# A change to a kernel

A Trainium2 kernel in Tile. Each change is traced through the code before it is run; then its result is given, and at the end why.

## The inputs

The reference program's inputs, by name, type and shape:

~~~text
x: float32 [8, 512, 256]
ctx_1024: float32 [8, 512, 256]
mask_1x1xSxS2_ik0: int32 [1, 1, 512, 512]
g_xattn: float32 [1]
g_ffn: float32 [1]
L0_xattn_wq: float32 [256, 256]
L0_xattn_bq: float32 [256]
L0_xattn_wk: float32 [256, 256]
L0_xattn_bk: float32 [256]
L0_xattn_wv: float32 [256, 256]
L0_xattn_bv: float32 [256]
L0_xattn_wo: float32 [256, 256]
L0_xattn_bo: float32 [256]
L0_ffn_router_w: float32 [256, 8]
L0_ffn_router_b: float32 [8]
L0_ffn_expert_up: float32 [8, 1024, 256]
L0_ffn_expert_down: float32 [8, 256, 1024]
~~~

## The kernel

This version passes the check below.

~~~python
from collections import deque
from contextlib import ExitStack
import concourse.bass as bass
import concourse.tile as tile
from concourse import mybir
from concourse.masks import make_identity
from concourse._compat import with_exitstack
F32 = mybir.dt.float32
I32 = mybir.dt.int32
U32 = mybir.dt.uint32
AF = mybir.ActivationFunctionType
ALU = mybir.AluOpType
AX = mybir.AxisListType
PSUM = bass.MemoryType.PSUM
P = 128
B, S, D = 8, 512, 256
H, DH = 16, 16
E, FF = 8, 1024
DC = D // P
QT = S // P
FC = FF // P
EPS = 1e-5
NEG = -1e9
RSQRT_MAGIC = 1597463007.0
@with_exitstack
def flamingo_layer(ctx: ExitStack, tc: tile.TileContext, a: dict, out: bass.AP):
    nc = tc.nc
    const = ctx.enter_context(tc.tile_pool(name="const", bufs=1))
    keep = ctx.enter_context(tc.tile_pool(name="keep", bufs=1))
    wpool = ctx.enter_context(tc.tile_pool(name="experts", bufs=2))
    def fixed(shape, name, dtype=F32):
        return const.tile(shape, dtype, tag=name, name=name)
    xs = [keep.tile([P, QT, D], F32, tag=f"x{b}", name=f"x{b}") for b in range(B)]
    x2T = [keep.tile([P, DC, S], F32, tag=f"x2T{b}", name=f"x2T{b}") for b in range(B)]
    comb = [keep.tile([P, QT, E], F32, tag=f"comb{b}", name=f"comb{b}") for b in range(B)]
    def token_rows(ap, b):
        return ap[b * S : (b + 1) * S, :].rearrange("(t p) d -> p t d", p=P)
    def load_x(b):
        nc.sync.dma_start(out=xs[b], in_=token_rows(a["x"], b))
    experts = {}
    def load_expert(e):
        up = wpool.tile([P, DC, FF], F32, tag="up", name=f"up{e}")
        down = wpool.tile([P, FC, D], F32, tag="down", name=f"down{e}")
        nc.sync.dma_start(out=up, in_=a["upT"][e].rearrange("(c p) f -> p c f", p=P))
        nc.sync.dma_start(out=down, in_=a["downT"][e].rearrange("(c p) d -> p c d", p=P))
        experts[e] = (up, down)
    load_x(0)
    w = {}
    for n in ("wqT", "wkT", "wvT", "woT"):
        w[n] = fixed([P, DC, D], n)
    bq = fixed([P, DC], "bq")
    bk = fixed([P, DC], "bk")
    bv = fixed([P, D], "bv")
    bo = fixed([P, D], "bo")
    rw = fixed([P, DC, E], "rw")
    rb = fixed([P, E], "rb")
    gates = fixed([P, 2], "gates")
    tg = fixed([P, 2], "tg")
    def load_w(n):
        nc.sync.dma_start(out=w[n], in_=a[n].rearrange("(c p) d -> p c d", p=P))
    nc.gpsimd.dma_start(out=bq, in_=a["bq"])
    nc.gpsimd.dma_start(out=bk, in_=a["bk"])
    nc.gpsimd.dma_start(out=bv, in_=a["bv"].partition_broadcast(P))
    nc.gpsimd.dma_start(out=bo, in_=a["bo"].partition_broadcast(P))
    nc.gpsimd.dma_start(out=rb, in_=a["rb"].partition_broadcast(P))
    nc.gpsimd.dma_start(out=gates[:, 0:1], in_=a["g_xattn"].partition_broadcast(P))
    nc.gpsimd.dma_start(out=gates[:, 1:2], in_=a["g_ffn"].partition_broadcast(P))
    nc.gpsimd.dma_start(out=rw, in_=a["rw"].rearrange("(c p) e -> p c e", p=P))
    ident = fixed([P, P], "ident")
    make_identity(nc, ident)
    ones = fixed([P, P], "ones")
    nc.gpsimd.memset(ones, 1.0)
    iota_i = fixed([P, E], "iota_i", I32)
    nc.gpsimd.iota(iota_i, pattern=[[1, E]], base=0, channel_multiplier=0)
    iota = fixed([P, E], "iota")
    nc.vector.tensor_copy(iota, iota_i)
    nc.scalar.activation(tg, gates, AF.Tanh)
    half = fixed([P, 2], "half")
    ident_v = ident.rearrange("p (g r i) -> p g r i", r=2, i=DH)
    for r in range(2):
        nc.vector.tensor_reduce(half[:, r : r + 1], ident_v[:, :, r, :], AX.XY, ALU.add)
    nc.vector.tensor_scalar(half, half, 1.0 / DH**0.5, None, ALU.mult)
    negm = fixed([P, QT, S], "negm")
    qscale = fixed([P, 2, S], "qscale")
    with ExitStack() as att:
        pool = lambda name, bufs, **kw: att.enter_context(tc.tile_pool(name=name, bufs=bufs, **kw))
        p2 = pool("att2", 2)
        p4 = pool("att4", 3)
        small = pool("small", 4)
        ps_s = pool("ps_s", 3, space=PSUM)
        ps_g = pool("ps_g", 3, space=PSUM)
        ps_av = pool("ps_av", 2, space=PSUM)
        def bank(name):
            return ps_g.tile([P, 512], F32, tag="g", name=name)
        ctxs = {}
        def load_ctx(b):
            t = p2.tile([P, DC, S], F32, tag="ctxT", name=f"ctxT{b}")
            nc.sync.dma_start(out=t, in_=a["ctxT"][b].rearrange("(c p) s -> p c s", p=P))
            ctxs[b] = t
        load_w("wkT")
        load_ctx(0)
        load_w("wqT")
        mask_i = p2.tile([P, QT, S], I32, tag="q", name="mask_i")
        nc.sync.dma_start(out=mask_i, in_=a["mask"].rearrange("(t p) k -> p t k", p=P))
        load_w("wvT")
        load_w("woT")
        nc.vector.tensor_scalar(negm, mask_i, 0.0, NEG, ALU.is_equal, ALU.mult)
        some = fixed([P, QT], "some")
        nc.vector.tensor_reduce(some, negm, AX.X, ALU.max)
        nc.vector.tensor_scalar(some, some, NEG / 2, None, ALU.is_gt)
        some_ps = bank("some_ps")
        for t in range(QT):
            diag = small.tile([P, P], F32, tag="diag", name=f"diag{t}")
            nc.vector.tensor_scalar(diag, ident, some[:, t : t + 1], None, ALU.mult)
            nc.tensor.matmul(some_ps[:, t * P : (t + 1) * P], lhsT=ones, rhs=diag, start=True, stop=True)
        for r in range(2):
            nc.vector.tensor_scalar(qscale[:, r, :], some_ps, half[:, r : r + 1], None, ALU.mult)
        def layernorm_scale(b, which):
            nm = f"{which}_{b}"
            mv = small.tile([P, QT, 2], F32, tag="mv", name=f"mv_{nm}")
            for t in range(QT):
                st = small.tile([P, 6], F32, tag="st", name=f"st_{nm}_{t}")
                nc.vector.bn_stats(st, xs[b][:, t, :])
                nc.vector.bn_aggr(mv[:, t, :], st)
            v = small.tile([P, QT], F32, tag="var", name=f"var_{nm}")
            nc.vector.tensor_scalar(v, mv[:, :, 1], EPS, None, ALU.add)
            y = small.tile([P, QT], F32, tag="rstd", name=f"rstd_{nm}")
            nc.vector.tensor_scalar(y.bitcast(I32), v.bitcast(I32), -0.5, RSQRT_MAGIC, ALU.mult, ALU.add)
            for i in range(3):
                yy = small.tile([P, QT], F32, tag="yy", name=f"yy_{nm}_{i}")
                nc.vector.tensor_tensor(yy, y, y, ALU.mult)
                hv = small.tile([P, QT], F32, tag="hv", name=f"hv_{nm}_{i}")
                nc.vector.scalar_tensor_tensor(hv, yy, -0.5, v, ALU.mult, ALU.mult)
                y2 = small.tile([P, QT], F32, tag="rstd", name=f"rstd_{nm}_{i}")
                nc.vector.scalar_tensor_tensor(y2, hv, 1.5, y, ALU.add, ALU.mult)
                y = y2
            return mv, y
        def normalized_T(b, which, dst):
            said = {}
            def stats():
                said["mv"], said["rstd"] = layernorm_scale(b, which)
                said["xn"] = p2.tile([P, QT, D], F32, tag="xn", name=f"xn_{which}_{b}")
            def scale(t):
                nc.vector.tensor_scalar(
                    said["xn"][:, t, :], xs[b][:, t, :],
                    said["mv"][:, t, 0:1], said["rstd"][:, t : t + 1], ALU.subtract, ALU.mult,
                )
            def turn(c):
                ps = bank(f"xnT_ps_{which}_{b}_{c}")
                for t in range(QT):
                    nc.tensor.transpose(ps[:, t * P : (t + 1) * P], said["xn"][:, t, c * P : (c + 1) * P], ident)
                nc.scalar.copy(dst[:, c, :], ps)
            return (
                [stats]
                + [lambda t=t: scale(t) for t in range(QT)]
                + [lambda c=c: turn(c) for c in range(DC)]
            )
        qkv = {}
        def prepare(b):
            xnT = p2.tile([P, DC, S], F32, tag="xnT", name=f"xnT{b}")
            kT = p2.tile([P, DC, S], F32, tag="kT", name=f"kT{b}")
            q = p2.tile([P, 2, DC, S], F32, tag="q", name=f"q{b}")
            v = p2.tile([P, QT, D], F32, tag="v", name=f"v{b}")
            qkv[b] = (q, kT, v)
            ctxT = ctxs[b]
            def project(wt, src, c, name):
                ps = bank(f"{name}_ps_{b}_{c}")
                for dc in range(DC):
                    nc.tensor.matmul(
                        ps, lhsT=w[wt][:, dc, c * P : (c + 1) * P], rhs=src[:, dc, :],
                        start=(dc == 0), stop=(dc == DC - 1),
                    )
                return ps
            def keys(c):
                ps = project("wkT", ctxT, c, "k")
                nc.scalar.activation(kT[:, c, :], ps, AF.Identity, bias=bk[:, c : c + 1])
            def queries(c):
                ps = project("wqT", xnT, c, "q")
                for r in range(2):
                    nc.vector.scalar_tensor_tensor(
                        q[:, r, c, :], ps, bq[:, c : c + 1], qscale[:, r, :], ALU.add, ALU.mult
                    )
            def values(t):
                ps = bank(f"v_ps_{b}_{t}")
                for dc in range(DC):
                    nc.tensor.matmul(
                        ps[:, :D], lhsT=ctxT[:, dc, t * P : (t + 1) * P], rhs=w["wvT"][:, dc, :],
                        start=(dc == 0), stop=(dc == DC - 1),
                    )
                nc.vector.tensor_tensor(v[:, t, :], ps[:, :D], bv, ALU.add)
            return (
                [lambda c=c: keys(c) for c in range(DC)]
                + normalized_T(b, "a", xnT)
                + [lambda c=c: queries(c) for c in range(DC)]
                + [lambda t=t: values(t) for t in range(QT)]
            )
        def over_e(ap):
            return ap.unsqueeze(2).to_broadcast([P, QT, E])
        def over_t(ap):
            return ap.unsqueeze(1).to_broadcast([P, QT, E])
        def finish(b):
            def route():
                def t3(name, dtype=F32):
                    return small.tile([P, QT, E], dtype, tag=name, name=f"{name}{b}", bufs=2)
                def t2(name):
                    return small.tile([P, QT], F32, tag=name, name=f"{name}{b}", bufs=2)
                ps = bank(f"route_ps{b}")
                for t in range(QT):
                    for dc in range(DC):
                        nc.tensor.matmul(
                            ps[:, t * E : (t + 1) * E], lhsT=x2T[b][:, dc, t * P : (t + 1) * P], rhs=rw[:, dc, :],
                            start=(dc == 0), stop=(dc == DC - 1),
                        )
                lg = t3("lg")
                nc.vector.tensor_tensor(
                    lg, ps[:, : QT * E].rearrange("p (t e) -> p t e", e=E), over_t(rb), ALU.add
                )
                mx = t2("mx")
                nc.vector.tensor_reduce(mx, lg, AX.X, ALU.max)
                nc.vector.tensor_tensor(lg, lg, over_e(mx), ALU.subtract)
                pr = t3("pr")
                nc.scalar.activation(pr, lg, AF.Exp)
                sm = t2("sm")
                nc.vector.tensor_reduce(sm, pr, AX.X, ALU.add)
                rs = t2("rs")
                nc.vector.reciprocal(rs, sm)
                nc.vector.tensor_tensor(pr, pr, over_e(rs), ALU.mult)
                top = t3("top")
                idx = t3("idx", U32)
                for t in range(QT):
                    nc.vector.max(top[:, t, :], pr[:, t, :])
                    nc.vector.max_index(idx[:, t, :], top[:, t, :], pr[:, t, :])
                ix = t3("ix")
                nc.vector.tensor_copy(ix, idx)
                parts = []
                for i in range(2):
                    c = t3(f"pick{i}")
                    nc.vector.tensor_tensor(c, over_t(iota), over_e(ix[:, :, i]), ALU.is_equal)
                    nc.vector.tensor_tensor(c, c, over_e(top[:, :, i]), ALU.mult)
                    parts.append(c)
                nc.vector.tensor_tensor(comb[b], parts[0], parts[1], ALU.add)
                nc.vector.tensor_scalar(comb[b], comb[b], tg[:, 1:2], None, ALU.mult)
            return normalized_T(b, "f", x2T[b]) + [route]
        def scores(b, t, h, rowsum):
            q, kT, _ = qkv[b]
            c, j, r = h // 8, (h % 8) // 2, h % 2
            lo = 32 * j
            ps = ps_s.tile([P, S], F32, tag="s", name=f"s_{b}_{t}_{h}")
            nc.tensor.matmul(
                ps, lhsT=q[lo : lo + 32, r, c, t * P : (t + 1) * P], rhs=kT[lo : lo + 32, c, :],
                start=True, stop=True,
            )
            pe = p4.tile([P, S], F32, tag="pe", name=f"pe_{b}_{t}_{h}", bufs=5)
            nmax = small.tile([P, 1], F32, tag="nmax", name=f"nmax_{b}_{t}_{h}", bufs=6)
            nc.vector.tensor_tensor_reduce(
                pe, ps, negm[:, t, :], scale=-1.0, scalar=3.0e38, op0=ALU.add, op1=ALU.min, accum_out=nmax
            )
            nc.scalar.activation(pe, pe, AF.Exp, bias=nmax, scale=-1.0, accum_out=rowsum[:, h : h + 1])
            return pe
        def weigh(b, t, h, pe, av, on_scalar):
            _, _, v = qkv[b]
            ps = bank(f"pT_ps_{b}_{t}_{h}")
            for k in range(QT):
                nc.tensor.transpose(ps[:, k * P : (k + 1) * P], pe[:, k * P : (k + 1) * P], ident)
            pT = p4.tile([P, S], F32, tag="pT", name=f"pT_{b}_{t}_{h}")
            if on_scalar:
                nc.scalar.copy(pT, ps)
            else:
                nc.vector.tensor_copy(pT, ps)
            for k in range(QT):
                nc.tensor.matmul(
                    av[:, h * DH : (h + 1) * DH], lhsT=pT[:, k * P : (k + 1) * P],
                    rhs=v[:, k, h * DH : (h + 1) * DH], start=(k == 0), stop=(k == QT - 1),
                )
        def project_out(b, t, av, rowsum):
            said = {}
            def norm():
                rinv = small.tile([P, H], F32, tag="rinv", name=f"rinv_{b}_{t}")
                nc.vector.reciprocal(rinv, rowsum)
                o = p2.tile([P, H, DH], F32, tag="o", name=f"o_{b}_{t}")
                nc.vector.tensor_tensor(
                    o, av.rearrange("p (h d) -> p h d", d=DH), rinv.unsqueeze(2).to_broadcast([P, H, DH]), ALU.mult
                )
                said["o"] = o.rearrange("p h d -> p (h d)")
            def turn():
                ps = bank(f"oT_ps_{b}_{t}")
                for c in range(DC):
                    nc.tensor.transpose(ps[:, c * P : (c + 1) * P], said["o"][:, c * P : (c + 1) * P], ident)
                oT = p2.tile([P, DC, P], F32, tag="oT", name=f"oT_{b}_{t}")
                nc.scalar.copy(oT.rearrange("p c q -> p (c q)"), ps[:, :D])
                said["oT"] = oT
            def add():
                ps = bank(f"proj_ps_{b}_{t}")
                for c in range(DC):
                    nc.tensor.matmul(
                        ps[:, :D], lhsT=said["oT"][:, c, :], rhs=w["woT"][:, c, :],
                        start=(c == 0), stop=(c == DC - 1),
                    )
                y = p2.tile([P, D], F32, tag="y", name=f"y_{b}_{t}")
                nc.vector.tensor_tensor(y, ps[:, :D], bo, ALU.add)
                nc.vector.scalar_tensor_tensor(
                    xs[b][:, t, :], y, tg[:, 0:1], xs[b][:, t, :], ALU.mult, ALU.add
                )
            return [norm, turn, add]
        ORDER = [8 * c + 2 * j + r for c in range(2) for r in range(2) for j in range(4)]
        BEHIND = 2
        waiting = deque()
        steps = deque()
        def second_stage():
            args, last = waiting.popleft()
            weigh(*args)
            if last is not None:
                soon.extend(project_out(*last))
        soon = deque()
        for step in prepare(0):
            step()
        n = 0
        for b in range(B):
            if b + 1 < B:
                load_x(b + 1)
                load_ctx(b + 1)
            if b == 1:
                load_expert(0)
                load_expert(1)
            later = deque(prepare(b + 1)) if b + 1 < B else deque()
            for t in range(QT):
                rowsum = small.tile([P, H], F32, tag="rowsum", name=f"rowsum_{b}_{t}")
                av = ps_av.tile([P, D], F32, tag="av", name=f"av_{b}_{t}")
                for i, h in enumerate(ORDER):
                    pe = scores(b, t, h, rowsum)
                    last = (b, t, av, rowsum) if i == H - 1 else None
                    waiting.append(((b, t, h, pe, av, n % 2 == 0), last))
                    n += 1
                    if len(waiting) > BEHIND:
                        second_stage()
                    if soon:
                        soon.popleft()()
                        if not soon and t == 0 and b > 0:
                            steps.extend(finish(b - 1))
                    elif steps and n % 2:
                        steps.popleft()()
                    elif later and t > 0 and n % 2:
                        later.popleft()()
            while steps:
                steps.popleft()()
            while later:
                later.popleft()()
        while waiting:
            second_stage()
        while soon:
            soon.popleft()()
        for step in finish(B - 1):
            step()
    with tc.tile_pool(name="hT", bufs=2) as hpool, tc.tile_pool(
        name="ps_h", bufs=4, space=PSUM
    ) as ps_h, tc.tile_pool(name="ps_o", bufs=4, space=PSUM) as ps_o:
        def go_up(e, b):
            up = experts[e][0]
            hT = hpool.tile([P, FC, S], F32, tag="hT", name=f"hT_{e}_{b}")
            for f in range(FC):
                ps = ps_h.tile([P, S], F32, tag="h", name=f"h_ps_{e}_{b}_{f}")
                for dc in range(DC):
                    nc.tensor.matmul(
                        ps, lhsT=up[:, dc, f * P : (f + 1) * P], rhs=x2T[b][:, dc, :],
                        start=(dc == 0), stop=(dc == DC - 1),
                    )
                nc.scalar.activation(hT[:, f, :], ps, AF.Gelu)
            return hT
        def go_down(e, b, hT):
            down = experts[e][1]
            for t in range(QT):
                ps = ps_o.tile([P, D], F32, tag="o", name=f"o_ps_{e}_{b}_{t}")
                for f in range(FC):
                    nc.tensor.matmul(
                        ps, lhsT=hT[:, f, t * P : (t + 1) * P], rhs=down[:, f, :],
                        start=(f == 0), stop=(f == FC - 1),
                    )
                nc.vector.scalar_tensor_tensor(
                    xs[b][:, t, :], ps, comb[b][:, t, e : e + 1], xs[b][:, t, :], ALU.mult, ALU.add
                )
            if e == E - 1:
                nc.sync.dma_start(out=token_rows(out, b), in_=xs[b])
        behind = None
        for e in range(E):
            for b in range(B):
                hT = go_up(e, b)
                if behind is not None:
                    go_down(*behind)
                    if b == 0 and 0 < e < E - 1:
                        load_expert(e + 1)
                behind = (e, b, hT)
        go_down(*behind)
def kernel(**inputs):
    import numpy as np
    import concourse.bacc as bacc
    from concourse.bass_utils import run_bass_kernel_spmd
    def flat(name, *shape):
        return np.ascontiguousarray(inputs[name]).reshape(*shape)
    def turned(name, *axes):
        return np.ascontiguousarray(np.asarray(inputs[name]).transpose(*axes))
    given = {
        "x": flat("x", B * S, D),
        "ctxT": turned("ctx_1024", 0, 2, 1),
        "mask": flat("mask_1x1xSxS2_ik0", S, S),
        "g_xattn": flat("g_xattn", 1),
        "g_ffn": flat("g_ffn", 1),
        "wqT": turned("L0_xattn_wq", 1, 0),
        "wkT": turned("L0_xattn_wk", 1, 0),
        "wvT": turned("L0_xattn_wv", 1, 0),
        "woT": turned("L0_xattn_wo", 1, 0),
        "bq": np.ascontiguousarray(flat("L0_xattn_bq", DC, P).T),
        "bk": np.ascontiguousarray(flat("L0_xattn_bk", DC, P).T),
        "bv": flat("L0_xattn_bv", D),
        "bo": flat("L0_xattn_bo", D),
        "rw": flat("L0_ffn_router_w", D, E),
        "rb": flat("L0_ffn_router_b", E),
        "upT": turned("L0_ffn_expert_up", 0, 2, 1),
        "downT": turned("L0_ffn_expert_down", 0, 2, 1),
    }
    nc = bacc.Bacc("TRN2", target_bir_lowering=False, num_devices=1)
    arrays, args = {}, {}
    for name, v in given.items():
        arrays[f"in_{name}"] = v
        args[name] = nc.dram_tensor(f"in_{name}", v.shape, mybir.dt.from_np(v.dtype), kind="ExternalInput").ap()
    out = nc.dram_tensor("out_0", (B * S, D), F32, kind="ExternalOutput").ap()
    with tile.TileContext(nc) as tc:
        flamingo_layer(tc, args, out)
    r = run_bass_kernel_spmd(nc, [arrays], core_ids=[0])
    return r.results[0]["out_0"].reshape(B, S, D)
~~~

## The check

Each version is built for the chip and then run in the instruction-level simulator with its race detector on. The run must end, and the outputs must be finite and agree with the reference within bounds. A version can fail by a data race, a semaphore race, a deadlock, NaN or inf, wrong values, a read of memory that it has not written, or a refusal by the build. The simulator fills memory that was never written with NaN and refuses most reads of bytes that still belong to an earlier tile. Tile gives a tile its slot at its first write; tiles of one tag take their slots in the order in which the code first writes them, while other ready work may be reordered; a deadlock over slots is found when the kernel is built.

## Change 1, to the kernel above

~~~diff
--- before.py
+++ after.py
@@ -27,7 +27,7 @@
     nc = tc.nc
     const = ctx.enter_context(tc.tile_pool(name="const", bufs=1))
     keep = ctx.enter_context(tc.tile_pool(name="keep", bufs=1))
-    wpool = ctx.enter_context(tc.tile_pool(name="experts", bufs=2))
+    first = ctx.enter_context(tc.tile_pool(name="expert0", bufs=1))
     def fixed(shape, name, dtype=F32):
         return const.tile(shape, dtype, tag=name, name=name)
     xs = [keep.tile([P, QT, D], F32, tag=f"x{b}", name=f"x{b}") for b in range(B)]
@@ -38,9 +38,9 @@
     def load_x(b):
         nc.sync.dma_start(out=xs[b], in_=token_rows(a["x"], b))
     experts = {}
-    def load_expert(e):
-        up = wpool.tile([P, DC, FF], F32, tag="up", name=f"up{e}")
-        down = wpool.tile([P, FC, D], F32, tag="down", name=f"down{e}")
+    def load_expert(e, pool):
+        up = pool.tile([P, DC, FF], F32, tag="up", name=f"up{e}")
+        down = pool.tile([P, FC, D], F32, tag="down", name=f"down{e}")
         nc.sync.dma_start(out=up, in_=a["upT"][e].rearrange("(c p) f -> p c f", p=P))
         nc.sync.dma_start(out=down, in_=a["downT"][e].rearrange("(c p) d -> p c d", p=P))
         experts[e] = (up, down)
@@ -87,6 +87,7 @@
         p2 = pool("att2", 2)
         p4 = pool("att4", 3)
         small = pool("small", 4)
+        vpool = pool("values", 1)
         ps_s = pool("ps_s", 3, space=PSUM)
         ps_g = pool("ps_g", 3, space=PSUM)
         ps_av = pool("ps_av", 2, space=PSUM)
@@ -97,6 +98,9 @@
             t = p2.tile([P, DC, S], F32, tag="ctxT", name=f"ctxT{b}")
             nc.sync.dma_start(out=t, in_=a["ctxT"][b].rearrange("(c p) s -> p c s", p=P))
             ctxs[b] = t
+        vals = [vpool.tile([P, QT, H, 2 * DH], F32, tag=f"v{i}", name=f"v{i}") for i in range(2)]
+        for t in vals:
+            nc.gpsimd.memset(t[:, :, :, DH:], 1.0)
         load_w("wkT")
         load_ctx(0)
         load_w("wqT")
@@ -139,7 +143,7 @@
             said = {}
             def stats():
                 said["mv"], said["rstd"] = layernorm_scale(b, which)
-                said["xn"] = p2.tile([P, QT, D], F32, tag="xn", name=f"xn_{which}_{b}")
+                said["xn"] = p2.tile([P, QT, D], F32, tag="xn", name=f"xn_{which}_{b}", bufs=1)
             def scale(t):
                 nc.vector.tensor_scalar(
                     said["xn"][:, t, :], xs[b][:, t, :],
@@ -157,10 +161,10 @@
             )
         qkv = {}
         def prepare(b):
-            xnT = p2.tile([P, DC, S], F32, tag="xnT", name=f"xnT{b}")
+            xnT = p2.tile([P, DC, S], F32, tag="xnT", name=f"xnT{b}", bufs=1)
             kT = p2.tile([P, DC, S], F32, tag="kT", name=f"kT{b}")
             q = p2.tile([P, 2, DC, S], F32, tag="q", name=f"q{b}")
-            v = p2.tile([P, QT, D], F32, tag="v", name=f"v{b}")
+            v = vals[b % 2]
             qkv[b] = (q, kT, v)
             ctxT = ctxs[b]
             def project(wt, src, c, name):
@@ -187,7 +191,10 @@
                         ps[:, :D], lhsT=ctxT[:, dc, t * P : (t + 1) * P], rhs=w["wvT"][:, dc, :],
                         start=(dc == 0), stop=(dc == DC - 1),
                     )
-                nc.vector.tensor_tensor(v[:, t, :], ps[:, :D], bv, ALU.add)
+                nc.vector.tensor_tensor(
+                    v[:, t, :, :DH], ps[:, :D].rearrange("p (h d) -> p h d", d=DH),
+                    bv.rearrange("p (h d) -> p h d", d=DH), ALU.add,
+                )
             return (
                 [lambda c=c: keys(c) for c in range(DC)]
                 + normalized_T(b, "a", xnT)
@@ -241,51 +248,61 @@
                 nc.vector.tensor_tensor(comb[b], parts[0], parts[1], ALU.add)
                 nc.vector.tensor_scalar(comb[b], comb[b], tg[:, 1:2], None, ALU.mult)
             return normalized_T(b, "f", x2T[b]) + [route]
-        def scores(b, t, h, rowsum):
+        def scores(b, h, t):
             q, kT, _ = qkv[b]
             c, j, r = h // 8, (h % 8) // 2, h % 2
             lo = 32 * j
-            ps = ps_s.tile([P, S], F32, tag="s", name=f"s_{b}_{t}_{h}")
+            ps = ps_s.tile([P, S], F32, tag="s", name=f"s_{b}_{h}_{t}")
             nc.tensor.matmul(
                 ps, lhsT=q[lo : lo + 32, r, c, t * P : (t + 1) * P], rhs=kT[lo : lo + 32, c, :],
                 start=True, stop=True,
             )
-            pe = p4.tile([P, S], F32, tag="pe", name=f"pe_{b}_{t}_{h}", bufs=5)
-            nmax = small.tile([P, 1], F32, tag="nmax", name=f"nmax_{b}_{t}_{h}", bufs=6)
+            pe = p4.tile([P, S], F32, tag="pe", name=f"pe_{b}_{h}_{t}", bufs=5)
+            nmax = small.tile([P, 1], F32, tag="nmax", name=f"nmax_{b}_{h}_{t}", bufs=6)
             nc.vector.tensor_tensor_reduce(
                 pe, ps, negm[:, t, :], scale=-1.0, scalar=3.0e38, op0=ALU.add, op1=ALU.min, accum_out=nmax
             )
-            nc.scalar.activation(pe, pe, AF.Exp, bias=nmax, scale=-1.0, accum_out=rowsum[:, h : h + 1])
+            nc.scalar.activation(pe, pe, AF.Exp, bias=nmax, scale=-1.0)
             return pe
-        def weigh(b, t, h, pe, av, on_scalar):
-            _, _, v = qkv[b]
-            ps = bank(f"pT_ps_{b}_{t}_{h}")
+        def turn_weights(b, h, t, pe, pT, on_vector):
+            ps = bank(f"pT_ps_{b}_{h}_{t}")
             for k in range(QT):
                 nc.tensor.transpose(ps[:, k * P : (k + 1) * P], pe[:, k * P : (k + 1) * P], ident)
-            pT = p4.tile([P, S], F32, tag="pT", name=f"pT_{b}_{t}_{h}")
-            if on_scalar:
-                nc.scalar.copy(pT, ps)
+            src = ps.rearrange("p (k q) -> p k q", q=P)
+            dst = pT[:, :, t * P : (t + 1) * P]
+            if on_vector:
+                nc.vector.tensor_copy(dst, src)
             else:
-                nc.vector.tensor_copy(pT, ps)
-            for k in range(QT):
-                nc.tensor.matmul(
-                    av[:, h * DH : (h + 1) * DH], lhsT=pT[:, k * P : (k + 1) * P],
-                    rhs=v[:, k, h * DH : (h + 1) * DH], start=(k == 0), stop=(k == QT - 1),
-                )
-        def project_out(b, t, av, rowsum):
+                nc.scalar.copy(dst, src)
+        def weigh(b, h, k, pT, av):
+            lo = 32 * ((h % 8) // 2)
+            nc.tensor.matmul(
+                av[lo : lo + 32, :], lhsT=qkv[b][2][:, k, h, :], rhs=pT[:, k, :], start=(k == 0), stop=(k == QT - 1)
+            )
+        def divide(b, c, r, av, o):
             said = {}
-            def norm():
-                rinv = small.tile([P, H], F32, tag="rinv", name=f"rinv_{b}_{t}")
-                nc.vector.reciprocal(rinv, rowsum)
-                o = p2.tile([P, H, DH], F32, tag="o", name=f"o_{b}_{t}")
+            def fetch():
+                said["raw"] = p2.tile([P, S], F32, tag="raw", name=f"raw_{b}_{c}_{r}")
+                nc.scalar.copy(said["raw"], av)
+            def turn():
+                ps = bank(f"o_ps_{b}_{c}_{r}")
+                for t in range(QT):
+                    nc.tensor.transpose(ps[:, t * P : (t + 1) * P], said["raw"][:, t * P : (t + 1) * P], ident)
+                parts = ps.rearrange("p (t j i) -> p t j i", t=QT, i=2 * DH)
+                rinv = small.tile([P, QT, 4], F32, tag="rinv", name=f"rinv_{b}_{c}_{r}")
+                nc.vector.reciprocal(rinv, parts[:, :, :, DH])
                 nc.vector.tensor_tensor(
-                    o, av.rearrange("p (h d) -> p h d", d=DH), rinv.unsqueeze(2).to_broadcast([P, H, DH]), ALU.mult
-                )
-                said["o"] = o.rearrange("p h d -> p (h d)")
+                    o.rearrange("p t (c j r) d -> p t c j r d", c=2, r=2)[:, :, c, :, r, :],
+                    parts[:, :, :, :DH], rinv.unsqueeze(3).to_broadcast([P, QT, 4, DH]), ALU.mult,
+                )
+            return [fetch, turn]
+        def project_out(b, t, o):
+            said = {}
             def turn():
+                row = o[:, t].rearrange("p h d -> p (h d)")
                 ps = bank(f"oT_ps_{b}_{t}")
                 for c in range(DC):
-                    nc.tensor.transpose(ps[:, c * P : (c + 1) * P], said["o"][:, c * P : (c + 1) * P], ident)
+                    nc.tensor.transpose(ps[:, c * P : (c + 1) * P], row[:, c * P : (c + 1) * P], ident)
                 oT = p2.tile([P, DC, P], F32, tag="oT", name=f"oT_{b}_{t}")
                 nc.scalar.copy(oT.rearrange("p c q -> p (c q)"), ps[:, :D])
                 said["oT"] = oT
@@ -301,17 +318,35 @@
                 nc.vector.scalar_tensor_tensor(
                     xs[b][:, t, :], y, tg[:, 0:1], xs[b][:, t, :], ALU.mult, ALU.add
                 )
-            return [norm, turn, add]
-        ORDER = [8 * c + 2 * j + r for c in range(2) for r in range(2) for j in range(4)]
+            return [turn, add]
         BEHIND = 2
-        waiting = deque()
-        steps = deque()
-        def second_stage():
-            args, last = waiting.popleft()
-            weigh(*args)
-            if last is not None:
-                soon.extend(project_out(*last))
-        soon = deque()
+        GROUPS = [(c, r) for c in range(2) for r in range(2)]
+        scored, weighing = deque(), deque()
+        soon, steps = deque(), deque()
+        open_tiles = {}
+        def second_stage(n):
+            b, h, t, pe = scored.popleft()
+            if t == 0:
+                open_tiles["pT"] = p2.tile([P, QT, S], F32, tag="pT", name=f"pT_{b}_{h}")
+            pT = open_tiles["pT"]
+            turn_weights(b, h, t, pe, pT, n % 3 == 0)
+            if t == QT - 1:
+                weighing.extend((b, h, k, pT) for k in range(QT))
+        def third_stage():
+            b, h, k, pT = weighing.popleft()
+            if k == 0 and h % 8 < 2:
+                open_tiles["av"] = ps_av.tile([P, S], F32, tag="av", name=f"av_{b}_{h}")
+            av = open_tiles["av"]
+            weigh(b, h, k, pT, av)
+            if k == QT - 1 and h % 8 >= 6:
+                if (h // 8, h % 2) == GROUPS[0]:
+                    open_tiles["o"] = p2.tile([P, QT, H, DH], F32, tag="o", name=f"o{b}", bufs=1)
+                o = open_tiles["o"]
+                soon.extend(divide(b, h // 8, h % 2, av, o))
+                if (h // 8, h % 2) == GROUPS[-1]:
+                    for t in range(QT):
+                        soon.extend(project_out(b, t, o))
+                    soon.extend(finish(b))
         for step in prepare(0):
             step()
         n = 0
@@ -319,39 +354,32 @@
             if b + 1 < B:
                 load_x(b + 1)
                 load_ctx(b + 1)
+                steps.extend(prepare(b + 1))
             if b == 1:
-                load_expert(0)
-                load_expert(1)
-            later = deque(prepare(b + 1)) if b + 1 < B else deque()
-            for t in range(QT):
-                rowsum = small.tile([P, H], F32, tag="rowsum", name=f"rowsum_{b}_{t}")
-                av = ps_av.tile([P, D], F32, tag="av", name=f"av_{b}_{t}")
-                for i, h in enumerate(ORDER):
-                    pe = scores(b, t, h, rowsum)
-                    last = (b, t, av, rowsum) if i == H - 1 else None
-                    waiting.append(((b, t, h, pe, av, n % 2 == 0), last))
-                    n += 1
-                    if len(waiting) > BEHIND:
-                        second_stage()
-                    if soon:
-                        soon.popleft()()
-                        if not soon and t == 0 and b > 0:
-                            steps.extend(finish(b - 1))
-                    elif steps and n % 2:
-                        steps.popleft()()
-                    elif later and t > 0 and n % 2:
-                        later.popleft()()
+                load_expert(0, first)
+            for c, r in GROUPS:
+                for h in range(8 * c + r, 8 * c + 8, 2):
+                    for t in range(QT):
+                        scored.append((b, h, t, scores(b, h, t)))
+                        if weighing:
+                            third_stage()
+                        if len(scored) > BEHIND:
+                            second_stage(n)
+                        n += 1
+                        if soon:
+                            soon.popleft()()
+                        elif steps:
+                            steps.popleft()()
             while steps:
                 steps.popleft()()
-            while later:
-                later.popleft()()
-        while waiting:
-            second_stage()
+        while scored:
+            second_stage(n)
+            n += 1
+        while weighing:
+            third_stage()
         while soon:
             soon.popleft()()
-        for step in finish(B - 1):
-            step()
-    with tc.tile_pool(name="hT", bufs=2) as hpool, tc.tile_pool(
+    with tc.tile_pool(name="expert", bufs=2) as rest, tc.tile_pool(name="hT", bufs=2) as hpool, tc.tile_pool(
         name="ps_h", bufs=4, space=PSUM
     ) as ps_h, tc.tile_pool(name="ps_o", bufs=4, space=PSUM) as ps_o:
         def go_up(e, b):
@@ -382,12 +410,12 @@
                 nc.sync.dma_start(out=token_rows(out, b), in_=xs[b])
         behind = None
         for e in range(E):
+            if e + 1 < E:
+                load_expert(e + 1, rest)
             for b in range(B):
                 hT = go_up(e, b)
                 if behind is not None:
                     go_down(*behind)
-                    if b == 0 and 0 < e < E - 1:
-                        load_expert(e + 1)
                 behind = (e, b, hT)
         go_down(*behind)
 def kernel(**inputs):
~~~

### Trace

1. Hunks in order.
- `wpool` (2 slots) becomes `first` (1 slot); `load_expert` takes a pool; tags "up", "down".
- `vpool`, `vals[0..1]` [P,4,16,32]; GpSimd memsets columns 16:32 to 1.0.
- `xn`, `xnT` get `bufs=1`; `v = vals[b % 2]`; `values` writes `v[:, t, :, :DH]`.
- `scores` loses `rowsum`; `turn_weights` fills `pT` [P,4,512]; `weigh` writes `av[lo:lo+32, :]` (ps_av, one full bank); `divide` adds "raw", "rinv", bank "g"; `project_out` reads `o[:, t]`.
- New queues `scored`, `weighing`; `o` has `bufs=1`.
- Main loop runs head outer, `t` inner; only expert 0 is loaded early.
- Pool `rest` (2 slots); `load_expert(e + 1, rest)` moves to the top of the `e` loop.

2. Values and ones. Does every byte of `v[:, k, h, :]` have a writer? The memset covers `DH:`, `values(t)` covers `:DH` for t = 0..3. Both precede `weigh`. GpSimd writes SBUF only. lhsT is [128 keys, 32], rhs `pT[:, k, :]` is [128, 512], output [32, 512]: rows 0..15 hold weighted values, rows 16..31 row sums. N = 512 fp32 fills one bank.

3. PSUM groups in `av`. Group (0,0) runs h = 0,2,4,6 at lo = 0,32,64,96, each with `start=(k == 0)`. The Trainium skill, "PSUM — Partial Sum Buffer", states that a first matmul clears bits only in the quadrants it writes, and that groups in different quadrants of a bank are independent. All four share one row tile, and `fetch` reads after h = 6. No group spoils another. In `divide`, column t*128 + j*32 + i matches `(t j i)`; i = 16 is the sum. Head 8c+2j+r matches `(c j r)`. Each vector op takes one PSUM input.

4. Pipeline timing, n local 0..63. `second_stage` at trip n handles item n−2, so head i gets its last `t` at n = 4i+5 and its weighs at 4i+6..4i+9. `pT` slots: head i+2 is first written at n = 4i+10, after the last read of head i at 4i+9. Two slots suffice. At most three `pe` are live, against 5 slots. Group g's last weigh falls at 16g+21; `fetch` pops on that trip or soon after, while `av` of group g+2 opens at 16g+38. That closes it.

5. Batch boundary. Group 3 of batch b ends at local n = 5 of batch b+1, which queues 2 + 8 + 8 = 18 steps, popped at n = 5..22. `steps` holds `prepare(b+2)`: keys ×2, stats, scale ×4, turn ×2, queries ×2, values ×4. Trips n = 0..4 pop keys(0), keys(1), stats, scale(0), scale(1). `stats` creates `xn_a` (`bufs=1`), and scale(0) writes it at n = 3. Trips 5,6 run `divide`, 7..14 run `project_out`, and 15 runs `stats` of `finish(b)`, creating `xn_f`. At n = 16, scale(0) of `finish` makes the first write of `xn_f`.

6. Is a slot free for `xn_f`? The one "xn" slot belongs to `xn_a_{b+2}`, released only after scale(2), scale(3) and both turns, which are traced at n = 23..26. `xn_a` was written first, so it holds the slot; `xn_f` must wait. The later instructions of `xn_a` need `mv`, `rstd`, `xs[b+2]` and a "g" bank. Ready work may be reordered, so scale(2), scale(3) can run ahead of the stalled write. The turns call `bank()`, tag "g", and tiles of one tag are first written in code order. Before them in code stand `xnT_ps_f_b_0` (n = 20) and `xnT_ps_f_b_1` (n = 21), whose first write is
`nc.tensor.transpose(ps[...], said["xn"][...], ident)`
reading `xn_f`. The cycle: `xnT_ps_a_{b+2}_0` (n = 25) is first written after `xnT_ps_f_b_0`; that needs `xn_f` written; `xn_f` needs the slot of `xn_a`; the slot frees only after the transposes into `xnT_ps_a`. It first forms at b = 0: in batch 1, `xn_a_2` against `xn_f_0`.

7. Check of the count in step 5. In batch 0, `soon` is empty until n = 21 and the 15 steps finish by n = 14. In batch 1 at n = 0..1 the weighs of head 14 (global 62..65) end; that is h = 13, and 13 % 8 = 5 does not trigger. Head 15 (h = 15) has its last `t` at global 65, weighs at 66..69, so local 5 holds. `soon` is empty on trips 0..4, and five steps pop. scale(0) and scale(1) are among them, so `xn_a_2` is written and open when `finish(0)` arrives. Had fewer than four steps popped, the cycle would not exist; five do.

8. Ring of "mv" and "rstd" across the same gap. "rstd" has 4 slots, and each `layernorm_scale` makes 4 tiles. The last `rstd` of `a_2` stays live until scale(3). `f_0` needs four tiles while three slots cycle; the earlier ones free as the Newton chain proceeds, and scale(2), scale(3) can move ahead. This adds no separate cycle.

9. `kT` at local n = 0 for b+2: the slot of `kT_b` is last read by scores at global 63 of batch b, so it is free. `vals[b % 2]` is rewritten by `values` at n ≥ 29, after the last weigh of batch b at n = 5. `o_{b+1}` is first written by `turn` after n = 22, past the `project_out` reads at n = 7..14. These hold.

10. Experts. `load_expert(1, rest)` at e = 0 and `load_expert(2, rest)` at e = 1 fill both slots. At e = 2, `down3` needs the slot of `down1`, last read by `go_down(1, 7)`, traced after the load. That reader needs `hT_1_7`, an "o" bank and `xs[7]`, none of which depends on `down3`, so the load merely waits. A stall, and no cycle by the slot order.

11. SBUF per partition in KiB. keep 65, const about 23, `first` 16, `vals` 16; att2: ctxT 8, q 16, kT 8, xn 4, xnT 4, pT 16, raw 4, o 4, oT 2, y 2 = 68; pe 10; small about 5. The total is near 203. The Trainium skill, "SBUF — State Buffer", gives about 208 usable. The sum stays under, with 4 to 5 to spare. PSUM is 3+3+2 = 8 banks.

12. Forecast. The slot cycle of steps 6–7 follows from code order alone: the single "xn" slot is held by `xn_a_2`, whose release needs a "g" bank ordered behind one that needs `xn_f_0`. It holds on every schedule and is found when the kernel is built, before any run could show a data fault. SBUF fits by step 11, so a space refusal ranks below it. The expected result is a deadlock.

Verdict before the run: it deadlocks (chance of passing: 8 in 100).

### Result

The version deadlocked.

~~~text
DeadlockException: Deadlock detected!
Tile ctxT4_3474 (needed by I-3475, InstDMACopy from kernel.py::99) is waiting for a slot of tag 'ctxT' of pool 'att2' (bufs=2); all of that tag's slots are held by ctxT2_1226, ctxT3_2352.
Tile xn_f_0_1583 (needed by I-1597, InstTensorScalarPtr from kernel.py::148) is waiting for a slot of tag 'xn' of pool 'att2' (bufs=1); all of that tag's slots are held by xn_a_2_1318.
Tile pe_1_5_0_1753 (needed by I-1755, InstCustomDveAnt from kernel.py::262) is waiting for a slot of tag 'pe' of pool 'att4' (bufs=5); all of that tag's slots are held by pe_1_1_3_1629, pe_1_3_0_1643, pe_1_3_1_1662, pe_1_3_2_1682, pe_1_3_3_1738.
Tile s_1_5_3_1801 (needed by I-1802, InstMatmult from kernel.py::256) is waiting for a slot of tag 's' of pool 'ps_s' (bufs=3); all of that tag's slots are held by s_1_5_0_1751, s_1_5_1_1772, s_1_5_2_1786.
If the tiles on a line above must be live at the same time, raise bufs= for their tag or give some of them another tag.
  line 454, in kernel: with tile.TileContext(nc) as tc:
~~~

## Trying a fix

Steps 5 to 7 found it: the message's xn_f_0_1583 waits on tag 'xn' (bufs=1), held by xn_a_2_1318. The `finish` steps in `soon` overtake a half-popped `prepare`. They belong behind it in `steps`, which keeps one slot; the tail must then drain `steps`.

~~~diff
--- before.py
+++ after.py
@@ -347,5 +347,5 @@
                     for t in range(QT):
                         soon.extend(project_out(b, t, o))
-                    soon.extend(finish(b))
+                    steps.extend(finish(b))
         for step in prepare(0):
             step()
@@ -380,4 +380,6 @@
         while soon:
             soon.popleft()()
+        while steps:
+            steps.popleft()()
     with tc.tile_pool(name="expert", bufs=2) as rest, tc.tile_pool(name="hT", bufs=2) as hpool, tc.tile_pool(
         name="ps_h", bufs=4, space=PSUM
~~~

Both turns of `xn_a_2` now precede the first write of `xn_f_0`. `steps` pops only when `soon` is empty, so `project_out` still comes first, and 39 pops fit the 64 trips of a batch. No space is added. Remaining risks are the total near 203 KiB, `down3` requested before the last reader of `down1` is traced, and values that no run has yet shown. A pass is likely. Chance of passing: 85 in 100.

The patched version passed the check.

The pass confirms that queueing `finish(b)` behind `prepare` cures the fault; the drain of `steps` at the tail is there to run `finish` of the last batch. The patched version was not run on a chip. Given up: the priority of `finish(b)`, traced at n = 27..34 in batch 1. A second "xn" slot is another place, not run.

## Why change 1 failed

The rule is in the check's text: tiles of one tag are first written in code order. It made a one-slot wait circular through the "g" banks. The message names no "g" tile, so that leg rests on the code. Before the change two things protected these lines: two "xn" slots, and an `elif` order that emptied `steps`, with `finish`, before `later`, with `prepare`.

On a chip. The build stops while the instructions are being ordered, so no program exists and nothing reaches a chip.

The trace in hindsight. Steps 6 and 7 decided it. Two numbers of step 6 are false. Group 0 of the new batch ends at n = 21 and adds two `divide` steps to `soon`, popped at n = 23, 24. So "traced at n = 23..26" is n = 25..28, and "`xnT_ps_a_{b+2}_0` (n = 25)" is n = 27. The same shift puts step 9's `values` at n = 31..34, within its stated bound. The patched version keeps the pools and the expert loop and passed, which bears out steps 10 and 11 in that neither a slot cycle nor a space refusal appeared. Step 7's claim about fewer than four popped steps was not run.

To carry over. When a change cuts a tag to `bufs=1` and two step queues both create tiles of it, check whether the code places the first write of a second tile between the first tile's first write and its last use. That alone is only a wait. It is a deadlock if a remaining use of the first tile depends on the second tile, by data or through a tile of another tag that code order places behind a consumer of the second tile.
